# A change to a kernel

A Trainium2 kernel in raw Bass for eight cores. Each change is traced through the code before it is run; then its result is given, and at the end why.

## The inputs

From the reference program:

~~~python
kernel_name = 'mk_recurrent_d1_jaxref_1024_9c03bb'
def setup_inputs(seed: int = 0):
    np.random.seed(seed)
    _w = jnp.asarray
    def _L0_attn_setup():
        import jax, jax.numpy as jnp
        import numpy as np
        EMBED_DIM = 1024
        NUM_HEADS = 16
        HEAD_DIM = EMBED_DIM // NUM_HEADS
        BATCH = 2
        SEQ = 2048
        key = jax.random.key(seed)
        ks = jax.random.split(key, 9)
        f16 = jnp.float16
        def w(k):
            return (jax.random.normal(k, (EMBED_DIM, EMBED_DIM), dtype=jnp.float32) * 0.02).astype(f16)
        def b(k):
            return (jax.random.normal(k, (EMBED_DIM,), dtype=jnp.float32) * 0.02).astype(f16)
        hidden = (jax.random.normal(ks[0], (BATCH, SEQ, EMBED_DIM), dtype=jnp.float32) * 0.5).astype(f16)
        return {'hidden_states': hidden, 'wq': w(ks[1]), 'bq': b(ks[2]), 'wk': w(ks[3]), 'bk': b(ks[4]), 'wv': w(ks[5]), 'bv': b(ks[6]), 'wo': w(ks[7]), 'bo': b(ks[8])}
    _L0_attn_in = _L0_attn_setup()
    def _L0_ffn_setup():
        import jax, jax.numpy as jnp
        import numpy as np
        R = 64
        key = jax.random.key(seed)
        k1, k2, k3 = jax.random.split(key, 3)
        B, S, D_IN, D_OUT = (8, 4096, 1024, 1024)
        x = jax.random.normal(k1, (B, S, D_IN), dtype=jnp.float32)
        weight = jax.random.normal(k2, (D_OUT, D_IN), dtype=jnp.float32) * (1.0 / np.sqrt(D_IN))
        disha = jax.random.normal(k3, (R, D_OUT), dtype=jnp.float32) * 0.01
        return {'x': x, 'weight': weight, 'disha': disha}
    _L0_ffn_in = _L0_ffn_setup()
    _d = {
        "L0_attn_hidden_states": _L0_attn_in["hidden_states"],
        "L0_attn_wq": _L0_attn_in["wq"],
        "L0_attn_bq": _L0_attn_in["bq"],
        "L0_attn_wk": _L0_attn_in["wk"],
        "L0_attn_bk": _L0_attn_in["bk"],
        "L0_attn_wv": _L0_attn_in["wv"],
        "L0_attn_bv": _L0_attn_in["bv"],
        "L0_attn_wo": _L0_attn_in["wo"],
        "L0_attn_bo": _L0_attn_in["bo"],
        "L0_ffn_weight": _L0_ffn_in["weight"],
        "L0_ffn_disha": _L0_ffn_in["disha"],
    }
    _x0 = _d["L0_attn_hidden_states"]
    _d["L0_attn_hidden_states"] = jax.random.normal(jax.random.fold_in(jax.random.key(seed), 1), (8, 2048, 1024), dtype=_x0.dtype)
    del _x0
    return _d
~~~

## The kernel

This version passes the check below. Parts that the changes do not touch are left out, as marked.

~~~python
import numpy as np
import concourse.bass as bass
import concourse.mybir as mybir
from concourse.bass_utils import run_bass_kernel_spmd
from contextlib import ExitStack
F32 = mybir.dt.float32
F16 = mybir.dt.float16
AF = mybir.ActivationFunctionType
ALU = mybir.AluOpType
T, E, H, D = 2048, 1024, 16, 64
NP = 128
NTT = T // NP
ECH = E // NP
NTC = 4
NPAIR = H // 2
MM_US = 0.2155
EXP_SET = "natural_log_exp_and_others"
def batches():
    out, u = [], 0
    for tc in range(NTC):
        for p in range(NPAIR):
            for sc in range(0, 4 * tc + 4, 2):
                out.append((tc, p, [(u + i, sc + i, max(0, sc + i - 4 * tc) * NP) for i in range(2)]))
                u += 2
    return out
def fillers(tc):
    q = []
    n = 4 * (tc + 1)
    for p in range(1, NPAIR):
        q += [("K", tc, p), ("Q", tc, p)]
        if tc < 3:
            if 2 <= p <= 5:
                q.append(("T", n + p - 2))
            if p <= 4:
                q.append(("LN", n + p - 1))
        if tc == 0 and p >= 4:
            q += [("WEFF", 2 * p - 8), ("WEFF", 2 * p - 7)]
        if tc == 1 and p <= 4:
            q += [("WEFF", 2 * p + 6), ("WEFF", 2 * p + 7)]
        if (tc, p) in GATES:
            q.append(("GB",) + GATES[tc, p])
    if tc < 3:
        q += [("V", tt, h) for tt in range(n, n + 4) for h in range(2)]
        q += [("K", tc + 1, 0), ("Q", tc + 1, 0)]
        if (tc, 8) in GATES:
            q.append(("GB",) + GATES[tc, 8])
    else:
        q += [("GB", 14, 15), ("WO",), ("GAP", 40)]
        q += [("O", tt, h) for tt in range(12) for h in range(2)]
    return q
GATES = {(1, 5): (0, 1), (1, 8): (2, 3), (2, 2): (4, 5), (2, 5): (6, 7), (2, 8): (8, 9), (3, 3): (10, 11),
         (3, 7): (12, 13)}
WEIGHT = {"T": 2, "LN": 0, "WEFF": 0, "WO": 0, "GB": 4 * ECH}
BOUNDARY = 16
def weight(w):
    return w[1] if w[0] == "GAP" else WEIGHT.get(w[0], ECH)
def schedule():
    order, due, tiles = [], [], []
    now = [0.0]
    bs = batches()
    def later(us, *token):
        due.append((now[0] + us, len(due), token))
    burst = [False]
    def advance(us):
        now[0] += us
        for d in sorted(x for x in due if x[0] <= now[0]):
            if not (burst[0] and d[2][0] in ("LNR", "LNA", "XL")):
                due.remove(d)
                order.append(d[2])
    def tile(kind, *which):
        n = len(tiles)
        tiles.append((kind,) + which)
        return n
    def evict(n):
        kind = tiles[n][0]
        order.append(("EV", n) + tiles[n])
        if kind == "Q" and tiles[n][1] * 8 + tiles[n][2] + 3 < 32:
            order.append(("WQK", tiles[n][1] * 8 + tiles[n][2] + 3))
        if kind == "V" and tiles[n][1:] == (NTT - 1, 1):
            order.append(("BO",))
        if kind == "O":
            tt, h = tiles[n][1:]
            later(2.5, "ST", tt, h)
            if h == 1 and tt + 2 < 12:
                later(2.5, "XR", tt + 2)
            if (tt, h) == (3, 1):
                order.append(("XF",))
    def whole(kind, *which):
        n = tile(kind, *which)
        if kind == "T":
            order.append(("T", n) + which)
            advance(0.6)
        else:
            order.append(("MM", n, 0, ECH))
            advance(ECH * MM_US)
        evict(n)
    def ln(tt):
        order.append(("LNS", tt))
        later(2.5, "LNR", tt)
        later(4.0, "LNA", tt)
        if tt + 2 < NTT:
            later(5.5, "XL", tt + 2)
    for c in range(3):
        order.append(("WQK", c))
    order += [("LNS", 0), ("LNR", 0), ("LNS", 1), ("LNR", 1), ("LNA", 0)]
    for tt in range(4):
        n = tile("T", tt)
        order.append(("T", n, tt))
        evict(n)
        if tt < 2:
            order += [("LNS", tt + 2), ("LNR", tt + 2)]
        if tt < 3:
            order.append(("LNA", tt + 1))
        for h in range(2):
            whole("V", tt, h)
    for tt in (4, 5):
        order.append(("XL", tt))
    order += [("WL", 0), ("WL", 1)]
    whole("K", 0, 0)
    whole("Q", 0, 0)
    cur = [None, 0]
    def fill(q, count):
        done = 0
        while done < count and (q or cur[0] is not None):
            if cur[0] is None:
                w = q.pop(0)
                if w[0] == "LN":
                    ln(w[1])
                    continue
                if w[0] == "WEFF":
                    order.append(w)
                    if w[1] + 2 < 2 * ECH:
                        order.append(("WL", w[1] + 2))
                    continue
                if w[0] == "WO":
                    order.append(w)
                    continue
                if w[0] == "GAP":
                    done += w[1]
                    continue
                if w[0] == "T":
                    whole(*w)
                    done += 2
                    continue
                if w[0] == "GB":
                    order.append(("SILU",))
                    burst[0] = True
                    for tt in w[1:]:
                        for h in range(2):
                            whole("G", tt, h)
                    burst[0] = False
                    order.append(("EXP",))
                    done += 4 * ECH
                    continue
                cur[0], cur[1] = tile(*w), 0
            n, a = cur
            b = min(ECH, a + count - done)
            order.append(("MM", n, a, b))
            advance((b - a) * MM_US)
            done += b - a
            cur[1] = b
            if b == ECH:
                evict(n)
                cur[0] = None
        return done
    lag = []
    def values(b):
        tc, p, units = bs[b]
        order.append(("PV", b))
        advance(sum(2 * (512 - off) for _, _, off in units) / 2400)
        if units[1][1] == 4 * tc + 3:
            k = tc * 8 + p
            order.append(("LNK", k))
            if k < 31:
                later(2.2, "NRM", k)
            return True
        return False
    xb = [(tt, h) for tt in range(12, 16) for h in range(2)]
    for tc in range(NTC):
        q = fillers(tc)
        total = sum(weight(w) for w in q)
        columns = sum(1024 - u[0][2] - u[1][2] for c, _, u in bs if c == tc)
        seen = emitted = 0
        if tc == 3:
            order += [("XR", 0), ("XR", 1)]
        for b, (c, p, units) in enumerate(bs):
            if c != tc:
                continue
            if units[0][1] == 0:
                while p > 0 and any(w[0] in "KQ" and w[1:] == (tc, p) for w in q):
                    emitted += fill(q, ECH)
                if cur[0] is not None and tiles[cur[0]][0] in "KQ":
                    emitted += fill(q, ECH - cur[1])
            order += [("S", b), ("E", b, 0)]
            n = sum(512 - off for _, _, off in units)
            advance(n / 2400 + 0.2)
            lag.append(b)
            end = len(lag) > 2 and values(lag.pop(0))
            order.append(("E", b, 1))
            if tc == 3 and p >= 6 and units[0][1] % 4 == 2 and xb:
                order.append(("XB",) + xb.pop(0))
            seen += n
            want = max(total * seen // columns - emitted, BOUNDARY if end else 0)
            if want > 0:
                emitted += fill(q, want)
        emitted += fill(q, 10000)
    while lag:
        values(lag.pop(0))
    last = [tile("O", tt, h) for tt in range(12, 16) for h in range(2)]
    for n in last[:6]:
        order.append(("MM", n, 0, ECH - 1))
    order.append(("NRM", 31))
    for n in last[:6]:
        order.append(("MM", n, ECH - 1, ECH))
    for i, n in enumerate(last):
        if i >= 6:
            order.append(("MM", n, 0, ECH))
        order.append(("EV", n) + tiles[n])
        order.append(("ST",) + tiles[n][1:])
    advance(100.0)
    assert not due and not xb
    return order, tiles
def build_program():
    nc = bass.Bass("TRN2", target_bir_lowering=False)
    x_d = nc.dram_tensor("x", [T, E], F16, kind="ExternalInput").ap()
    wqk_d = nc.dram_tensor("wqk", [NPAIR, NP, 2 * ECH * NP], F16, kind="ExternalInput").ap()
    wv_d = nc.dram_tensor("wv", [2, NP, ECH, 512], F16, kind="ExternalInput").ap()
    wo_d = nc.dram_tensor("wo", [NP, ECH, E], F16, kind="ExternalInput").ap()
    wT_d = nc.dram_tensor("wT", [E, E], F32, kind="ExternalInput").ap()
    disha_d = nc.dram_tensor("disha", [64, E], F32, kind="ExternalInput").ap()
    bqk_d = nc.dram_tensor("bqk", [NP, 2 * ECH], F16, kind="ExternalInput").ap()
    bv_d = nc.dram_tensor("bv", [1, E], F16, kind="ExternalInput").ap()
    bo_d = nc.dram_tensor("bo", [1, E], F16, kind="ExternalInput").ap()
    tri_d = nc.dram_tensor("tri", [NP, NP], F16, kind="ExternalInput").ap()
    eye_d = nc.dram_tensor("eye", [NP, NP], F16, kind="ExternalInput").ap()
    out_d = nc.dram_tensor("out", [T, E], F32, kind="ExternalOutput").ap()
    base = (nc.sbuf_base + 31) // 32 * 32
    top = nc.sbuf_top
    used = 0
    def at(name, shape, dtype, off=None):
        nonlocal used
        per = int(np.prod(shape[1:])) * mybir.dt.size(dtype)
        if off is None:
            off = used
            used += (per + 31) // 32 * 32
        assert base + off + per <= top, (name, off, per, top - base)
        return nc.alloc_sbuf_tensor_at(name, shape, dtype, offset=base + off)
    KT = at("KT", [NP, ECH, T], F16)
    Vp = at("Vp", [NP, NTT, NPAIR, 192], F16)
    XG = at("XG", [NP, NTT + 1, ECH, NP], F16)
    o_QA = used
    QA = [at(f"QA{i}", [NP, ECH, 512], F16) for i in range(NTC - 1)]
# ... lines 253 to 255 left out
    wv = at("wv_sb", [NP, 2, ECH, 512], F16)
    wo = at("wo_sb", [NP, ECH, E], F16, o_weff)
    QA.append(at("QA3", [NP, ECH, 512], F16, o_wv))
    esb = [at(f"esb{i}", [NP, 512], F32, o_wv + 8192 + 2048 * i) for i in range(4)]
    o_wqk = used
    wqk = [at(f"wqk{i}", [NP, 2, ECH, NP], F16) for i in range(3)]
    o_PT = used
    PT = [at(f"PT{i}", [NP, 2, 512], F16) for i in range(6)]
    Rb = [at(f"Rb{i}", [NP, 512], F32) for i in range(2)]
    xin = [at(f"xin{i}", [NP, E], F16) for i in range(2)]
    o_xn = used
    xn = at("xn", [NP, E], F16)
    tmp = at("tmp", [NP, 512], F32, o_xn)
    tri = at("tri_sb", [NP, NP], F16)
    eye = at("eye_sb", [NP, NP], F16)
    o_bvo = used
    bvb = at("bvb", [NP, E], F16)
    bob = at("bob", [NP, E], F16, o_bvo)
# ... lines 274 to 288 left out
    ORDER, TILES = schedule()
    BS = batches()
    UNITS = [(u, tc, p, sc, off) for tc, p, units in BS for u, sc, off in units]
    masks = list(np.cumsum([1 if sc >= 4 * tc else 0 for _, tc, _, sc, _ in UNITS]))
    nth, seen = [], {}
    for t in TILES:
        nth.append(seen.get(t[0], 0))
        seen[t[0]] = nth[-1] + 1
    o_nth = {t[1:]: nth[n] for n, t in enumerate(TILES) if t[0] == "O"}
    tile_no = {t: n for n, t in enumerate(TILES)}
    def bank_of(n):
        k = n - (len(TILES) - 8)
        if k < 0 or k >= 6:
            return n % 2
        return (n % 2) if k < 2 else 2 + (k - 2)
    with ExitStack() as ctx:
        e = ctx.enter_context
        PSS = e(nc.psum_tensor("PSS", [NP, 4, 512], F32))
        PSO = e(nc.psum_tensor("PSO", [NP, 2, 512], F32))
        PSF = e(nc.psum_tensor("PSF", [NP, 2, 512], F32))
        sem = lambda n: e(nc.semaphore(n))
        s_eye, s_tri, s_bqk16, s_bv, s_bo, s_d2 = (sem(n) for n in ("s_eye", "s_tri", "s_bqk16", "s_bv", "s_bo", "s_d2"))
        s_wv = [sem(f"s_wv{i}") for i in range(2)]
        s_wo = sem("s_wo")
        s_wqk = [sem(f"s_wqk{i}") for i in range(3)]
        s_wt = [sem(f"s_wt{i}") for i in range(2)]
        s_xf = [sem(f"s_xf{i}") for i in range(4)]
        s_x = [sem(f"s_x{i}") for i in range(2)]
# ... lines 317 to 319 left out
        s_tile = sem("s_tile")
        s_ev = {k: sem(f"s_ev{k}") for k in "TVKQGO"}
        s_s, s_exp, s_mask, s_pv = sem("s_s"), sem("s_exp"), sem("s_mask"), sem("s_pv")
        s_lnl, s_rb, s_nrm = sem("s_lnl"), sem("s_rb"), sem("s_nrm")
        s_mul, s_add, s_addp, s_bog, s_xb = (sem(n) for n in ("s_mul", "s_add", "s_addp", "s_bog", "s_xb"))
        s_out = [sem(f"s_out{i}") for i in range(4)]
        s_outlast = sem("s_outlast")
        block = e(nc.Block())
        def ps(n):
            b = bank_of(n)
            return PSF[:, b, :] if b < 2 else PSS[:, b - 2, :]
        psT = [PSF.ap().bitcast(F16)[:, i, :] for i in range(2)]
        tri2 = bass.AP(tri.ap().tensor, tri.ap().offset, [list(tri.ap().ap[0]), [0, 2], [1, NP]])
        def out_buffer(m):
            return esb[m % 4] if m < 24 else elast[m - 24]
        def keys(tc, ec):
            return XG[:, 4 * tc + 1:4 * tc + 5, ec, :]
        @block.sync
        def sync_program(sp):
            sp.dma_start(out=xfirst[0][:], in_=x_d[0:NP, :]).then_inc(s_xf[0], 16)
            sp.dma_start(out=eye[:], in_=eye_d).then_inc(s_eye, 16)
            for tt in range(1, 3):
                sp.dma_start(out=xfirst[tt][:], in_=x_d[tt * NP:(tt + 1) * NP, :]).then_inc(s_xf[tt], 16)
            sp.dma_start(out=wv[:, 0], in_=wv_d[0]).then_inc(s_wv[0], 16)
            sp.dma_start(out=xfirst[3][:], in_=x_d[3 * NP:4 * NP, :]).then_inc(s_xf[3], 16)
            sp.dma_start(out=bvb[:], in_=bv_d.to_broadcast([NP, E])).then_inc(s_bv, 16)
            sp.dma_start(out=wv[:, 1], in_=wv_d[1]).then_inc(s_wv[1], 16)
            sp.dma_start(out=bqk16[:], in_=bqk_d).then_inc(s_bqk16, 16)
            sp.dma_start(out=tri[:], in_=tri_d).then_inc(s_tri, 16)
            for t in ORDER:
                if t[0] == "WQK":
                    c = t[1]
                    if c >= 3:
                        sp.wait_ge(s_tile, tile_no["Q", (c - 3) // 8, (c - 3) % 8] + 1)
                    sp.dma_start(out=wqk[c % 3][:], in_=wqk_d[c % 8].rearrange(
                        "p (a e o) -> p a e o", a=2, e=ECH)).then_inc(s_wqk[c % 3], 16)
                elif t[0] == "XL" and t[1] >= 4:
                    tt = t[1]
                    if tt >= 6:
                        sp.wait_ge(s_xn, tt - 1)
                    sp.dma_start(out=xin[tt % 2][:], in_=x_d[tt * NP:(tt + 1) * NP, :]).then_inc(s_x[tt % 2], 16)
                elif t[0] == "WL":
                    i, ec, h = t[1], t[1] // 2, t[1] % 2
# ... lines 363 to 369 left out
                elif t[0] == "BO":
                    sp.wait_ge(s_ev["V"], 2 * NTT)
                    sp.dma_start(out=bob[:], in_=bo_d.to_broadcast([NP, E])).then_inc(s_bo, 16)
                elif t[0] == "WO":
                    sp.wait_ge(s_tile, tile_no["G", NTT - 1, 1] + 1)
                    sp.dma_start(out=wo[:], in_=wo_d).then_inc(s_wo, 16)
                elif t[0] == "XR":
# ... lines 377 to 379 left out
                    else:
                        sp.wait_ge(s_add, 2 * tt - 2)
                    sp.dma_start(out=xin[tt % 2][:], in_=x_d[tt * NP:(tt + 1) * NP, :]).then_inc(s_x[tt % 2], 16)
                elif t[0] == "XF":
                    sp.wait_ge(s_tile, tile_no["O", 3, 1] + 1)
                    for i in range(4):
                        sp.dma_start(out=xlast[i][:], in_=x_d[(12 + i) * NP:(13 + i) * NP, :]).then_inc(s_xl, 16)
                elif t[0] == "ST":
                    _, tt, h = t
                    m = o_nth[tt, h]
                    if m >= 24 and m % 2 == 0:
                        sp.wait_ge(s_addp, (m - 24) // 2 + 1)
                    else:
                        sp.wait_ge(s_add, m + 1 if m < 24 else 24 + (m - 24) // 2 + 1)
                    sp.dma_start(out=out_d[tt * NP:(tt + 1) * NP, h * 512:(h + 1) * 512],
                                 in_=out_buffer(m)[:]).then_inc(s_out[m % 4] if m < 24 else s_outlast, 16)
            for i in range(4):
                sp.wait_ge(s_out[i], 16 * len(range(i, 24, 4)))
            sp.wait_ge(s_outlast, 16 * 8)
        @block.tensor
        def tensor_program(pe):
            pe.wait_ge(s_eye, 16)
            def bank_free(n):
                if n >= 2 and bank_of(n) < 2:
                    before = n - 2 if n < len(TILES) - 2 else n - 6
                    pe.wait_ge(s_ev[TILES[before][0]], nth[before] + 1)
            for t in ORDER:
                if t[0] == "T":
                    _, n, tt = t
                    pe.wait_ge(s_xn, tt + 1)
                    bank_free(n)
                    for j in range(ECH):
                        ins = pe.transpose(psT[n % 2][:, j * NP:(j + 1) * NP], xn[:, j * NP:(j + 1) * NP], eye[:])
                    ins.then_inc(s_tile, 1)
                elif t[0] == "MM":
                    _, n, a, b = t
                    kind, i, j = TILES[n]
                    if a == 0:
                        bank_free(n)
                        if kind == "V":
                            pe.wait_ge(s_ev["T"], i + 1)
                            pe.wait_ge(s_wv[j], 16)
                        elif kind in "KQ":
                            pe.wait_ge(s_ev["T"], 4 * i + 4)
                            pe.wait_ge(s_wqk[(8 * i + j) % 3], 16 * ((8 * i + j) // 3 + 1))
                        elif kind == "G":
                            pe.wait_ge(s_weff, 2 * ECH)
                        else:
                            pe.wait_ge(s_nrm, 8 * (i // 4) + 8 - (b < ECH and i >= 12))
                            pe.wait_ge(s_wo, 16)
                            if bank_of(n) >= 2:
                                pe.wait_ge(s_exp, len(UNITS))
                    elif kind == "O" and i >= 12:
                        pe.wait_ge(s_nrm, 32)
                    for ec in range(a, b):
                        if kind == "V":
# ... lines 436 to 445 left out
                    if b == ECH:
                        ins.then_inc(s_tile, 1)
                elif t[0] == "S":
                    tc, p, units = BS[t[1]]
                    if units[0][1] == 0:
                        pe.wait_ge(s_ev["K"], 8 * tc + p + 1)
                        pe.wait_ge(s_ev["Q"], 8 * tc + p + 1)
                    for i, (u, sc, off) in enumerate(units):
                        if u >= 2:
                            pe.wait_ge(s_exp, u - 1)
                        for h in range(2):
                            ins = pe.matmul(PSS[:, 2 * i + h, off:512],
# ... lines 458 to 460 left out
                elif t[0] == "PV":
                    tc, p, units = BS[t[1]]
                    for u, sc, off in units:
                        if sc >= 4 * tc:
                            pe.wait_ge(s_mask, int(masks[u]))
                        else:
                            pe.wait_ge(s_exp, u + 1)
                        if sc == 0 and u > 0:
                            pe.wait_ge(s_nrm, 8 * tc + p)
                        pe.wait_ge(s_ev["V"], 2 * sc + p // 4 + 1)
                        if u == 0:
                            pe.wait_ge(s_ones, 1)
                        first, last = sc == 0, sc == 4 * tc + 3
                        pe.matmul(PSO[:, 0, off:512], Vp[:, sc, p, 0:128], PT[u % 6][:, 0, off:512],
                                  start=first, stop=last)
                        pe.matmul(PSO[:, 1, off:512], Vp[:, sc, p, 64:192], PT[u % 6][:, 1, off:512],
                                  start=first, stop=last).then_inc(s_pv, 1)
        @block.vector
        def vector_program(dve):
            for t in ORDER:
                if t[0] == "LNS":
# ... lines 482 to 485 left out
                    else:
                        x = xin[tt % 2]
                        dve.wait_ge(s_x[tt % 2], 16 * (tt // 2 - 1))
                    if tt >= 2:
                        dve.wait_ge(s_mv, tt - 1)
# ... lines 491 to 496 left out
                elif t[0] == "LNA":
                    tt = t[1]
                    dve.wait_ge(s_rstd, tt + 1)
                    if tt >= 1:
                        dve.wait_ge(s_tile, tile_no["T", tt - 1] + 1)
                    x = xfirst[tt] if tt < 4 else xin[tt % 2]
                    dve.tensor_scalar(xn[:], x[:], mv[tt % 2][:, 0:1], rstd[tt % 2][:],
                                      ALU.subtract, ALU.mult).then_inc(s_xn, 1)
                elif t[0] == "WEFF":
                    ec, h = t[1] // 2, t[1] % 2
# ... lines 507 to 511 left out
                elif t[0] == "EV" and t[2] == "T" and t[3] >= 4:
                    _, n, _, tt = t
                    dve.wait_ge(s_tile, n + 1)
                    dve.tensor_copy(XG[:, tt + 1, :, :].rearrange("p a b -> p (a b)"), psT[n % 2]).then_inc(s_ev["T"], 1)
                elif t[0] == "EV" and t[2] == "V":
                    _, n, _, tt, h = t
                    if tt + h == 0:
                        dve.wait_ge(s_bv, 16)
                    dve.wait_ge(s_tile, n + 1)
                    v = Vp[:, tt, 4 * h:4 * h + 4, :]
                    v = bass.AP(v.tensor, v.offset, [list(v.ap[0]), [192, 4], [128, 2], [1, 64]])
                    dve.tensor_tensor(v, ps(n).rearrange("p (a b c) -> p a b c", a=4, b=2),
                                      bvb[:, h * 512:(h + 1) * 512].rearrange("p (a b c) -> p a b c", a=4, b=2),
                                      ALU.add).then_inc(s_ev["V"], 1)
                elif t[0] == "EV" and t[2] in "KQ":
                    _, n, kind, tc, p = t
                    if kind == "K" and tc + p == 0:
                        dve.wait_ge(s_bqk16, 16)
                        dve.tensor_copy(bqk[:], bqk16[:]).then_inc(s_cst, 1)
                        dve.wait_ge(s_cst, 1)
                    dve.wait_ge(s_tile, n + 1)
                    if kind == "K":
                        dve.tensor_scalar(KT[:, p, tc * 512:(tc + 1) * 512], ps(n), bqk[:, p:p + 1], None,
                                          ALU.add).then_inc(s_ev["K"], 1)
                    else:
                        if tc == 2 and p == 0:
                            dve.wait_ge(s_weff, 2 * ECH)
                        dve.tensor_scalar(QA[tc][:, p, :], ps(n), bqk[:, 8 + p:9 + p], None,
                                          ALU.add).then_inc(s_ev["Q"], 1)
                elif t[0] == "EV" and t[2] == "O":
                    _, n, _, tt, h = t
                    m = nth[n]
                    c = slice(h * 512, (h + 1) * 512)
                    g = XG[:, tt, 4 * h:4 * h + 4, :].rearrange("p a b -> p (a b)")
                    dve.wait_ge(s_tile, n + 1)
                    dve.wait_ge(s_ev["G"], 2 * tt + h + 1)
                    if m < 24:
                        if m == 0:
                            dve.wait_ge(s_bo, 16)
                        else:
                            dve.wait_ge(s_add, m)
                        dve.tensor_tensor(tmp[:], ps(n), bob[:, c], ALU.add).then_inc(s_ev["O"], 1)
                        dve.wait_ge(s_ev["O"], m + 1)
                        dve.tensor_tensor(tmp[:], tmp[:], g, ALU.mult).then_inc(s_mul, 1)
                        dve.wait_ge(s_mul, m + 1)
                        dve.wait_ge(s_x[tt % 2], 16 * (6 + tt // 2 + 1))
                        if m >= 4:
                            dve.wait_ge(s_out[m % 4], 16 * (m // 4))
                        dve.tensor_tensor(esb[m % 4][:], tmp[:], xin[tt % 2][:, c], ALU.add).then_inc(s_add, 1)
                    else:
                        if m == 30:
                            dve.wait_ge(s_addp, 1)
                            dve.wait_ge(s_add, 25)
                        t_m = tlast[(m - 24) % 6]
                        dve.tensor_tensor(t_m[:], ps(n), g, ALU.mult).then_inc(s_ev["O"], 1)
                        if m % 2 == 1:
                            dve.wait_ge(s_ev["O"], m + 1)
                            dve.wait_ge(s_xb, m - 23)
                            dve.tensor_tensor(out_buffer(m)[:], out_buffer(m)[:], t_m[:], ALU.add).then_inc(s_add, 1)
                elif t[0] == "NRM":
                    k = t[1]
                    tc, p = k // 8, k % 8
                    dve.wait_ge(s_rb, k + 1)
                    dve.tensor_tensor(QA[tc][0:64, p, :], PSO[0:64, 0, :], Rb[k % 2][0:64, :], ALU.mult)
                    dve.tensor_tensor(QA[tc][64:128, p, :], PSO[64:128, 1, :], Rb[k % 2][64:128, :],
                                      ALU.mult).then_inc(s_nrm, 1)
        @block.scalar
        def scalar_program(act):
            act.preload_act_table_set(EXP_SET)
            act.wait_ge(s_cst0, 1)
            for t in ORDER:
                if t[0] == "LNR":
                    tt = t[1]
                    act.wait_ge(s_mv, tt + 1)
                    if tt >= 2:
                        act.wait_ge(s_xn, tt - 1)
                    act.activation(lnv[tt % 2][:], mv[tt % 2][:, 1:2], AF.Ln, bias=epsc[:]).then_inc(s_ln, 1)
                    act.wait_ge(s_ln, tt + 1)
                    act.activation(rstd[tt % 2][:], lnv[tt % 2][:], AF.Exp, scale=-0.5).then_inc(s_rstd, 1)
                elif t[0] == "SILU":
                    act.preload_act_table(AF.Silu)
                elif t[0] == "EXP":
                    act.preload_act_table_set(EXP_SET)
                elif t[0] == "EV" and t[2] == "G":
                    _, n, _, tt, h = t
                    act.wait_ge(s_tile, n + 1)
                    g = XG[:, tt, 4 * h:4 * h + 4, :].rearrange("p a b -> p (a b)")
                    act.activation(g, ps(n), AF.Silu).then_inc(s_ev["G"], 1)
                elif t[0] == "EV" and t[2] == "T" and t[3] < 4:
                    _, n, _, tt = t
                    act.wait_ge(s_tile, n + 1)
                    act.activation(XG[:, tt + 1, :, :].rearrange("p a b -> p (a b)"), psT[n % 2],
                                   AF.Copy).then_inc(s_ev["T"], 1)
                elif t[0] == "E":
                    tc, p, units = BS[t[1]]
# ... lines 607 to 612 left out
                elif t[0] == "LNK":
# ... lines 614 to 618 left out
                    R = Rb[k % 2]
                    act.activation(R[0:64, :], PSO[64:128, 0, :], AF.Ln)
                    act.activation(R[64:128, :], PSO[0:64, 1, :], AF.Ln).then_inc(s_lnl, 1)
                    act.wait_ge(s_lnl, k + 1)
                    act.activation(R[:], R[:], AF.Exp, scale=-1.0).then_inc(s_rb, 1)
        @block.gpsimd
        def gpsimd_program(pool):
# ... lines 626 to 629 left out
            for t in ORDER:
                if t[0] == "S":
                    tc, p, units = BS[t[1]]
                    for u, sc, off in units:
                        if sc >= 4 * tc:
                            pool.wait_ge(s_exp, u + 1)
                            a = PT[u % 6][:, :, off:off + NP]
                            pool.tensor_tensor(a, a, tri2, ALU.mult).then_inc(s_mask, 1)
                elif t[0] == "XB":
                    _, tt, h = t
                    m = o_nth[tt, h]
                    c = slice(h * 512, (h + 1) * 512)
                    if m == 24:
                        pool.wait_ge(s_bo, 16)
                        pool.wait_ge(s_xl, 64)
                        pool.wait_ge(s_tile, tile_no["Q", 3, 7] + 1)
                    if m == 30:
                        pool.wait_ge(s_tile, tile_no["O", 7, 1] + 1)
                    pool.wait_ge(s_ev["G"], 2 * tt + h + 1)
                    g = XG[:, tt, 4 * h:4 * h + 4, :].rearrange("p a b -> p (a b)")
                    pool.tensor_tensor(out_buffer(m)[:], bob[:, c], g, ALU.mult).then_inc(s_bog, 1)
                    pool.wait_ge(s_bog, m - 23)
                    pool.tensor_tensor(out_buffer(m)[:], out_buffer(m)[:], xlast[tt - 12][:, c],
                                       ALU.add).then_inc(s_xb, 1)
                elif t[0] == "EV" and t[2] == "O":
                    _, n, _, tt, h = t
                    m = nth[n]
                    if m >= 24 and m % 2 == 0:
                        pool.wait_ge(s_ev["O"], m + 1)
                        pool.tensor_tensor(out_buffer(m)[:], out_buffer(m)[:], tlast[(m - 24) % 6][:],
                                           ALU.add).then_inc(s_addp, 1)
    return nc
def make_inputs(inputs):
    f16 = np.float16
    x = np.asarray(inputs["L0_attn_hidden_states"])
    wq = np.asarray(inputs["L0_attn_wq"])
    wk = np.asarray(inputs["L0_attn_wk"])
    wv = np.asarray(inputs["L0_attn_wv"])
# ... lines 668 to 673 left out
    disha = np.asarray(inputs["L0_ffn_disha"])
    def by_pair(a):
        return a.reshape(NPAIR, NP, ECH, NP).transpose(0, 3, 2, 1)
    def by_row(a):
        return np.ascontiguousarray(a.reshape(E, ECH, NP).transpose(2, 1, 0))
    common = dict(
        wqk=np.ascontiguousarray(np.stack([by_pair(wk), by_pair(wq)], axis=2)).reshape(NPAIR, NP, 2 * ECH * NP),
        wv=np.ascontiguousarray(by_row(wv).reshape(NP, ECH, 2, 512).transpose(2, 0, 1, 3)), wo=by_row(wo),
# ... lines 682 to 689 left out
    return [dict(x=np.ascontiguousarray(x[b]), **common) for b in range(8)]
def kernel(**inputs):
    in_maps = make_inputs(inputs)
    nc = build_program()
    res = run_bass_kernel_spmd(nc, in_maps, core_ids=list(range(8)))
    return np.stack([res.results[b]["out"] for b in range(8)], axis=0)
~~~

## The check

Each version is built for the chip and then run in the instruction-level simulator with its race detector on. The run must end, and the outputs must be finite and agree with the reference within bounds. A version can fail by a data race, a semaphore race, a deadlock, NaN or inf, wrong values, a read of memory that it has not written, or a refusal by the build. The simulator fills memory that was never written with NaN and refuses most reads of bytes that still belong to an earlier tile.

## Change 1, to the kernel above

~~~diff
--- before.py
+++ after.py
@@ -24,43 +24,33 @@
                 u += 2
     return out
 def fillers(tc):
-    q = []
-    n = 4 * (tc + 1)
-    for p in range(1, NPAIR):
-        q += [("K", tc, p), ("Q", tc, p)]
-        if tc < 3:
-            if 2 <= p <= 5:
-                q.append(("T", n + p - 2))
-            if p <= 4:
-                q.append(("LN", n + p - 1))
-        if tc == 0 and p >= 4:
-            q += [("WEFF", 2 * p - 8), ("WEFF", 2 * p - 7)]
-        if tc == 1 and p <= 4:
-            q += [("WEFF", 2 * p + 6), ("WEFF", 2 * p + 7)]
-        if (tc, p) in GATES:
-            q.append(("GB",) + GATES[tc, p])
-    if tc < 3:
-        q += [("V", tt, h) for tt in range(n, n + 4) for h in range(2)]
-        q += [("K", tc + 1, 0), ("Q", tc + 1, 0)]
-        if (tc, 8) in GATES:
-            q.append(("GB",) + GATES[tc, 8])
-    else:
-        q += [("GB", 14, 15), ("WO",), ("GAP", 40)]
-        q += [("O", tt, h) for tt in range(12) for h in range(2)]
+    n = 4 * tc
+    K = [[("K", t, p), ("Q", t, p)] for t in (tc, tc + 1) for p in range(NPAIR)]
+    v0, v1 = ([("V", tt, h) for tt in range(n, n + 4)] for h in range(2))
+    if tc == 3:
+        o = [("O", tt, h) for tt in range(12) for h in range(2)]
+        return [v0 + K[2][:1], K[2][1:] + K[3] + K[4][:1], K[4][1:] + K[5] + K[6] + K[7] + v1[:1], v1[1:3],
+                v1[3:] + o[:4], o[4:11], o[11:18], o[18:]]
+    q = [K[1] if tc == 0 else v0, K[2] + v1[:1], K[3] + v1[1:2], K[4] + v1[2:], K[5], K[6], K[7], K[8] + K[9]]
+    for i in range(4):
+        q[i].append(("LN", n + 4 + i))
+        q[i + 1].insert(1, ("T", n + 4 + i))
+    for i in range(16):
+        if i // 2 == 4 * tc + (i // 2) % 4:
+            q[(4 if tc == 0 else 0) + i // 2 % 4].append(("WEFF", i))
     return q
-GATES = {(1, 5): (0, 1), (1, 8): (2, 3), (2, 2): (4, 5), (2, 5): (6, 7), (2, 8): (8, 9), (3, 3): (10, 11),
-         (3, 7): (12, 13)}
-WEIGHT = {"T": 2, "LN": 0, "WEFF": 0, "WO": 0, "GB": 4 * ECH}
-BOUNDARY = 16
+GATES = {(1, 5): (0, 1), (1, 6): (2, 3), (1, 7): (4, 5), (2, 2): (6, 7), (2, 7): (8, 9), (3, 0): (10, 11),
+         (3, 2): (12, 13), (3, 3): (14, 15)}
+WEIGHT = {"T": 2, "LN": 0, "WEFF": 0}
 def weight(w):
-    return w[1] if w[0] == "GAP" else WEIGHT.get(w[0], ECH)
+    return WEIGHT.get(w[0], ECH)
 def schedule():
     order, due, tiles = [], [], []
     now = [0.0]
+    burst = [False]
     bs = batches()
     def later(us, *token):
         due.append((now[0] + us, len(due), token))
-    burst = [False]
     def advance(us):
         now[0] += us
         for d in sorted(x for x in due if x[0] <= now[0]):
@@ -80,9 +70,11 @@
             order.append(("BO",))
         if kind == "O":
             tt, h = tiles[n][1:]
-            later(2.5, "ST", tt, h)
+            wait = max([0.0] + [x[0] - now[0] for x in due if x[2][0] == "NRM"])
+            later(wait, "OM", n, tt, h)
+            later(wait + 2.2, "ST", tt, h)
             if h == 1 and tt + 2 < 12:
-                later(2.5, "XR", tt + 2)
+                later(wait + 2.2, "XR", tt + 2)
             if (tt, h) == (3, 1):
                 order.append(("XF",))
     def whole(kind, *which):
@@ -100,22 +92,17 @@
         later(4.0, "LNA", tt)
         if tt + 2 < NTT:
             later(5.5, "XL", tt + 2)
-    for c in range(3):
-        order.append(("WQK", c))
-    order += [("LNS", 0), ("LNR", 0), ("LNS", 1), ("LNR", 1), ("LNA", 0)]
+    order += [("LNS", 0), ("LNR", 0), ("LNA", 0), ("LNS", 1), ("LNR", 1), ("LNS", 2), ("LNR", 2)]
     for tt in range(4):
-        n = tile("T", tt)
-        order.append(("T", n, tt))
-        evict(n)
-        if tt < 2:
-            order += [("LNS", tt + 2), ("LNR", tt + 2)]
+        whole("T", tt)
         if tt < 3:
             order.append(("LNA", tt + 1))
-        for h in range(2):
-            whole("V", tt, h)
-    for tt in (4, 5):
-        order.append(("XL", tt))
-    order += [("WL", 0), ("WL", 1)]
+        if tt == 0:
+            order += [("LNS", 3), ("LNR", 3)]
+        if tt > 0:
+            whole("V", tt - 1, 0)
+    whole("V", 3, 0)
+    order += [("XL", 4), ("XL", 5), ("WL", 0), ("WL", 1)]
     whole("K", 0, 0)
     whole("Q", 0, 0)
     cur = [None, 0]
@@ -132,25 +119,9 @@
                     if w[1] + 2 < 2 * ECH:
                         order.append(("WL", w[1] + 2))
                     continue
-                if w[0] == "WO":
-                    order.append(w)
-                    continue
-                if w[0] == "GAP":
-                    done += w[1]
-                    continue
                 if w[0] == "T":
                     whole(*w)
                     done += 2
-                    continue
-                if w[0] == "GB":
-                    order.append(("SILU",))
-                    burst[0] = True
-                    for tt in w[1:]:
-                        for h in range(2):
-                            whole("G", tt, h)
-                    burst[0] = False
-                    order.append(("EXP",))
-                    done += 4 * ECH
                     continue
                 cur[0], cur[1] = tile(*w), 0
             n, a = cur
@@ -163,6 +134,23 @@
                 evict(n)
                 cur[0] = None
         return done
+    def gate(tts):
+        done = fill([], ECH)
+        order.append(("SILU",))
+        burst[0] = True
+        for tt in tts:
+            for h in range(2):
+                whole("G", tt, h)
+        burst[0] = False
+        order.append(("EXP",))
+        if tts == (14, 15):
+            order.append(("WO",))
+        return done
+    def needed(q, want):
+        done = 0
+        while any(w in q for w in want) or (cur[0] is not None and tiles[cur[0]] in want):
+            done += fill(q, ECH - cur[1] if cur[0] is not None else ECH)
+        return done
     lag = []
     def values(b):
         tc, p, units = bs[b]
@@ -172,52 +160,68 @@
             k = tc * 8 + p
             order.append(("LNK", k))
             if k < 31:
-                later(2.2, "NRM", k)
-            return True
-        return False
+                later(2.3, "NRM", k)
+            return tc, p
+        return None
     xb = [(tt, h) for tt in range(12, 16) for h in range(2)]
+    q, over = [], 0
     for tc in range(NTC):
-        q = fillers(tc)
-        total = sum(weight(w) for w in q)
-        columns = sum(1024 - u[0][2] - u[1][2] for c, _, u in bs if c == tc)
-        seen = emitted = 0
         if tc == 3:
             order += [("XR", 0), ("XR", 1)]
-        for b, (c, p, units) in enumerate(bs):
-            if c != tc:
-                continue
-            if units[0][1] == 0:
-                while p > 0 and any(w[0] in "KQ" and w[1:] == (tc, p) for w in q):
-                    emitted += fill(q, ECH)
-                if cur[0] is not None and tiles[cur[0]][0] in "KQ":
-                    emitted += fill(q, ECH - cur[1])
-            order += [("S", b), ("E", b, 0)]
-            n = sum(512 - off for _, _, off in units)
-            advance(n / 2400 + 0.2)
-            lag.append(b)
-            end = len(lag) > 2 and values(lag.pop(0))
-            order.append(("E", b, 1))
-            if tc == 3 and p >= 6 and units[0][1] % 4 == 2 and xb:
-                order.append(("XB",) + xb.pop(0))
-            seen += n
-            want = max(total * seen // columns - emitted, BOUNDARY if end else 0)
-            if want > 0:
-                emitted += fill(q, want)
-        emitted += fill(q, 10000)
-    while lag:
-        values(lag.pop(0))
+        slots = fillers(tc)
+        for p in range(NPAIR):
+            mine = [b for b, x in enumerate(bs) if x[:2] == (tc, p)]
+            over += needed(q, [("K", tc, p), ("Q", tc, p)])
+            q += slots[p]
+            quota = sum(weight(w) for w in slots[p]) - over
+            act = [sum(0.22 + 2 * (512 - off) * 0.83e-3 for _, _, off in bs[b][2]) for b in mine]
+            own = [sum(3 * (512 - off) / 2400 for _, _, off in bs[b][2]) + 0.2 for b in mine]
+            before = (tc, p - 1) if p else (tc - 1, 7)
+            if before not in GATES and before[0] >= 0:
+                act[1] += 2.0
+            level = (sum(own) + max(quota, 0) * MM_US) / sum(act)
+            share = [max(0.0, level * a - o) / MM_US for a, o in zip(act, own)]
+            scale = max(quota, 0) / sum(share)
+            due_by, emitted = 0.0, 0
+            for i, b in enumerate(mine):
+                units = bs[b][2]
+                order.extend([("S", b), ("E", b, 0)])
+                advance(sum(512 - off for _, _, off in units) / 2400 + 0.2)
+                lag.append(b)
+                end = None
+                if len(lag) > 2:
+                    c, r, old = bs[lag[0]]
+                    for u, sc, _ in old:
+                        emitted += needed(q, [("V", sc, r // 4)])
+                    end = values(lag.pop(0))
+                order.append(("E", b, 1))
+                if tc == 3 and p >= 6 and units[0][1] in ((2, 6, 10, 14) if p == 6 else (0, 2, 6, 8)):
+                    order.append(("XB",) + xb.pop(0))
+                if end in GATES:
+                    emitted += gate(GATES[end])
+                due_by += share[i] * scale
+                want = int(due_by + 0.5) - emitted
+                if want > 0:
+                    emitted += fill(q, want)
+            over = emitted - quota
+    fill(q, 10000)
+    assert not q
     last = [tile("O", tt, h) for tt in range(12, 16) for h in range(2)]
-    for n in last[:6]:
+    values(lag.pop(0))
+    for n in last[:2]:
+        order.append(("MM", n, 0, ECH - 1))
+    values(lag.pop(0))
+    for n in last[2:4]:
         order.append(("MM", n, 0, ECH - 1))
     order.append(("NRM", 31))
-    for n in last[:6]:
+    advance(100.0)
+    for n in last[:4]:
         order.append(("MM", n, ECH - 1, ECH))
     for i, n in enumerate(last):
-        if i >= 6:
+        if i >= 4:
             order.append(("MM", n, 0, ECH))
         order.append(("EV", n) + tiles[n])
         order.append(("ST",) + tiles[n][1:])
-    advance(100.0)
     assert not due and not xb
     return order, tiles
 def build_program():
@@ -263,9 +267,7 @@
     PT = [at(f"PT{i}", [NP, 2, 512], F16) for i in range(6)]
     Rb = [at(f"Rb{i}", [NP, 512], F32) for i in range(2)]
     xin = [at(f"xin{i}", [NP, E], F16) for i in range(2)]
-    o_xn = used
     xn = at("xn", [NP, E], F16)
-    tmp = at("tmp", [NP, 512], F32, o_xn)
     tri = at("tri_sb", [NP, NP], F16)
     eye = at("eye_sb", [NP, NP], F16)
     o_bvo = used
@@ -295,6 +297,8 @@
         nth.append(seen.get(t[0], 0))
         seen[t[0]] = nth[-1] + 1
     o_nth = {t[1:]: nth[n] for n, t in enumerate(TILES) if t[0] == "O"}
+    BY_DVE = [27, 31]
+    BY_POOL = [24, 25, 26, 28, 29, 30]
     tile_no = {t: n for n, t in enumerate(TILES)}
     def bank_of(n):
         k = n - (len(TILES) - 8)
@@ -343,14 +347,17 @@
             sp.dma_start(out=wv[:, 0], in_=wv_d[0]).then_inc(s_wv[0], 16)
             sp.dma_start(out=xfirst[3][:], in_=x_d[3 * NP:4 * NP, :]).then_inc(s_xf[3], 16)
             sp.dma_start(out=bvb[:], in_=bv_d.to_broadcast([NP, E])).then_inc(s_bv, 16)
-            sp.dma_start(out=wv[:, 1], in_=wv_d[1]).then_inc(s_wv[1], 16)
             sp.dma_start(out=bqk16[:], in_=bqk_d).then_inc(s_bqk16, 16)
             sp.dma_start(out=tri[:], in_=tri_d).then_inc(s_tri, 16)
+            for c in range(3):
+                sp.dma_start(out=wqk[c][:], in_=wqk_d[c].rearrange(
+                    "p (a e o) -> p a e o", a=2, e=ECH)).then_inc(s_wqk[c], 16)
+                if c == 1:
+                    sp.dma_start(out=wv[:, 1], in_=wv_d[1]).then_inc(s_wv[1], 16)
             for t in ORDER:
                 if t[0] == "WQK":
                     c = t[1]
-                    if c >= 3:
-                        sp.wait_ge(s_tile, tile_no["Q", (c - 3) // 8, (c - 3) % 8] + 1)
+                    sp.wait_ge(s_tile, tile_no["Q", (c - 3) // 8, (c - 3) % 8] + 1)
                     sp.dma_start(out=wqk[c % 3][:], in_=wqk_d[c % 8].rearrange(
                         "p (a e o) -> p a e o", a=2, e=ECH)).then_inc(s_wqk[c % 3], 16)
                 elif t[0] == "XL" and t[1] >= 4:
@@ -387,10 +394,12 @@
                 elif t[0] == "ST":
                     _, tt, h = t
                     m = o_nth[tt, h]
-                    if m >= 24 and m % 2 == 0:
-                        sp.wait_ge(s_addp, (m - 24) // 2 + 1)
+                    if m < 24:
+                        sp.wait_ge(s_add, m + 1)
+                    elif m in BY_DVE:
+                        sp.wait_ge(s_add, 24 + BY_DVE.index(m) + 1)
                     else:
-                        sp.wait_ge(s_add, m + 1 if m < 24 else 24 + (m - 24) // 2 + 1)
+                        sp.wait_ge(s_addp, BY_POOL.index(m) + 1)
                     sp.dma_start(out=out_d[tt * NP:(tt + 1) * NP, h * 512:(h + 1) * 512],
                                  in_=out_buffer(m)[:]).then_inc(s_out[m % 4] if m < 24 else s_outlast, 16)
             for i in range(4):
@@ -425,7 +434,7 @@
                         elif kind == "G":
                             pe.wait_ge(s_weff, 2 * ECH)
                         else:
-                            pe.wait_ge(s_nrm, 8 * (i // 4) + 8 - (b < ECH and i >= 12))
+                            pe.wait_ge(s_nrm, 8 * (i // 4) + 8 - (b < ECH))
                             pe.wait_ge(s_wo, 16)
                             if bank_of(n) >= 2:
                                 pe.wait_ge(s_exp, len(UNITS))
@@ -467,7 +476,7 @@
                             pe.wait_ge(s_exp, u + 1)
                         if sc == 0 and u > 0:
                             pe.wait_ge(s_nrm, 8 * tc + p)
-                        pe.wait_ge(s_ev["V"], 2 * sc + p // 4 + 1)
+                        pe.wait_ge(s_ev["V"], nth[tile_no["V", sc, p // 4]] + 1)
                         if u == 0:
                             pe.wait_ge(s_ones, 1)
                         first, last = sc == 0, sc == 4 * tc + 3
@@ -548,26 +557,28 @@
                     if m < 24:
                         if m == 0:
                             dve.wait_ge(s_bo, 16)
-                        else:
-                            dve.wait_ge(s_add, m)
-                        dve.tensor_tensor(tmp[:], ps(n), bob[:, c], ALU.add).then_inc(s_ev["O"], 1)
-                        dve.wait_ge(s_ev["O"], m + 1)
-                        dve.tensor_tensor(tmp[:], tmp[:], g, ALU.mult).then_inc(s_mul, 1)
-                        dve.wait_ge(s_mul, m + 1)
-                        dve.wait_ge(s_x[tt % 2], 16 * (6 + tt // 2 + 1))
                         if m >= 4:
                             dve.wait_ge(s_out[m % 4], 16 * (m // 4))
-                        dve.tensor_tensor(esb[m % 4][:], tmp[:], xin[tt % 2][:, c], ALU.add).then_inc(s_add, 1)
+                        dve.tensor_tensor(esb[m % 4][:], ps(n), bob[:, c], ALU.add).then_inc(s_ev["O"], 1)
                     else:
                         if m == 30:
-                            dve.wait_ge(s_addp, 1)
-                            dve.wait_ge(s_add, 25)
+                            dve.wait_ge(s_addp, 2)
                         t_m = tlast[(m - 24) % 6]
                         dve.tensor_tensor(t_m[:], ps(n), g, ALU.mult).then_inc(s_ev["O"], 1)
-                        if m % 2 == 1:
+                        if m in BY_DVE:
                             dve.wait_ge(s_ev["O"], m + 1)
                             dve.wait_ge(s_xb, m - 23)
                             dve.tensor_tensor(out_buffer(m)[:], out_buffer(m)[:], t_m[:], ALU.add).then_inc(s_add, 1)
+                elif t[0] == "OM":
+                    _, n, tt, h = t
+                    m = nth[n]
+                    c = slice(h * 512, (h + 1) * 512)
+                    g = XG[:, tt, 4 * h:4 * h + 4, :].rearrange("p a b -> p (a b)")
+                    dve.wait_ge(s_ev["O"], m + 1)
+                    dve.tensor_tensor(esb[m % 4][:], esb[m % 4][:], g, ALU.mult).then_inc(s_mul, 1)
+                    dve.wait_ge(s_mul, m + 1)
+                    dve.wait_ge(s_x[tt % 2], 16 * (6 + tt // 2 + 1))
+                    dve.tensor_tensor(esb[m % 4][:], esb[m % 4][:], xin[tt % 2][:, c], ALU.add).then_inc(s_add, 1)
                 elif t[0] == "NRM":
                     k = t[1]
                     tc, p = k // 8, k % 8
@@ -654,7 +665,7 @@
                 elif t[0] == "EV" and t[2] == "O":
                     _, n, _, tt, h = t
                     m = nth[n]
-                    if m >= 24 and m % 2 == 0:
+                    if m in BY_POOL:
                         pool.wait_ge(s_ev["O"], m + 1)
                         pool.tensor_tensor(out_buffer(m)[:], out_buffer(m)[:], tlast[(m - 24) % 6][:],
                                            ALU.add).then_inc(s_addp, 1)
~~~

### Trace

1. Diff, in order:
   - `fillers`: per-pair slots; V is split into h=0 (`v0`) and h=1 (`v1`).
   - `GATES`, `WEIGHT`: new gate positions; GB, WO and GAP weights go.
   - `evict`: adds an `OM` token; ST and XR come later.
   - Prologue: T, LN and V reordered; the WQK 0–2 tokens go.
   - `fill`, `gate`, `needed`, main loop: new order of MM, G, PV and XB.
   - Tail: four O tiles split instead of six.
   - Memory: `tmp` removed.
   - `BY_DVE`, `BY_POOL`: counts of s_add and s_addp.
   - Sync: wqk 0–2 loaded up front.
   - PE: O wait is `- (b < ECH)`; the PV wait on V uses `nth`.
   - DVE: O eviction split into EV and OM on `esb`.
   - Pool: `m in BY_POOL`.

2. Prologue. The order is LNS0, LNR0, LNA0, LNS1, LNR1, LNS2, LNR2, T0, EV, LNA1, LNS3. `mv[0]` is rewritten by LNS2 only after LNA0 has been issued, and `mv[1]` by LNS3 after LNA1. LNR2 on ScalarE waits `s_xn` >= 1, which LNA0 gives. LNS bodies are partly left out, so only the order is judged. LNA1 waits for T0's `s_tile`, which protects `xn`. No cycle appears.

3. The wqk loads. Chunks 0–2 each raise their own semaphore to 16. K(0,0) waits `16 * (0 // 3 + 1)` = 16. Token c=3 waits for Q(0,0)'s tile, which was the last reader of `wqk[0]`. The counts agree.

4. PV's V count. `nth` follows the order of TILES, and DVE evicts V in that order. For sc=0, p=4, `nth[tile_no["V",0,1]]+1` covers exactly that tile. `needed(q, [("V", sc, r // 4)])` puts the tile ahead of the PV. Closed by `emitted += needed(...)`.

5. Do the gates destroy xT that is still wanted? G(tt) writes XG[tt], which holds xT of tt-1. Gate (12,13) after pair (3,2) writes XG[12] and XG[13], that is xT 11 and 12. `keys(3)` is XG[13:17]. Slot 2 of tc=3 ends with K/Q up to pair 7 and then V(12,1), and `gate` first finishes the current tile by `fill([], ECH)`. Gate (14,15) after (3,3) overwrites xT13 and xT14, whose V(13,1) and V(14,1) are in slot 3; V(15,1) reads XG[16], which is never overwritten. The plan holds for XG.

6. V's other operand is `wv`. The layout lines are unchanged: `QA.append(at("QA3", [NP, ECH, 512], F16, o_wv))` and `esb` at `o_wv + 8192`. The definition of `o_wv` is among the left-out lines 253–255; its name and the two 8192-byte halves match `wv`, of size 2·8·512·2 = 16384 bytes. On that basis QA3[:, p, :] (1024 bytes) is the very bytes of wv[:, 0, p, :], since wv's row [512] F16 is also 1024 bytes.

7. When is wv[:,0] last read, and when is QA3 first written? In the old fillers for tc=2, `("V", tt, h) for tt in range(n, n+4)` with n=12 preceded `("K", 3, 0), ("Q", 3, 0)`, so every V came first. In the new code, tc=2 slot 7 is `K[8] + K[9]`: K(3,0), Q(3,0), K(3,1), Q(3,1). V(12..15, 0) are `v0` in slot 0 of tc=3, where n = 12. `needed(q, [K(3,0), Q(3,0)])` runs before `q += slots[0]`. Hence on every schedule Q(3,0) precedes V(12,0), and Q(3,1), queued ahead, does too.

8. Does a wait hold the Q eviction back? The DVE branch waits `s_tile` n+1, and only for `tc == 2 and p == 0` does it wait for `s_weff`. It then writes `QA[tc][:, p, :]`. Nothing waits for V(15,0). So Q(3,0) overwrites wv[:,0,0,:] and Q(3,1) overwrites wv[:,0,1,:] while four V tiles have yet to use them.

9. Is the Q(3,1) write at least ordered against V(12,0)'s read? Take the tile number of V(12,0) as n; Q(3,1) is n-1 and K(3,1) is n-2. `bank_free(n)` waits for tile n-2, that is `s_ev["K"]` >= 26. V(12,0) then waits `s_ev["T"]` >= 13 and `s_wv[0]`. The S of pair (3,0) waits `s_ev["Q"]` >= 25, which covers Q(3,0) but not the 26th increment, Q(3,1). The PV between them waits on mask, exp and older V counts, none of which follows the 26th Q.

10. Could a gate put other tiles between them? Gate (2,7) is emitted on batch i=1 of pair (3,0), since i=0 pops the second-last batch of (2,7). For i=0: act is 2.14 and own 1.48; the sums are about 15.85 and 10.88; the quota is 5 tiles, 40 matmuls, 8.62 us. The level is about 1.23 and the share about (2.63 − 1.48)/0.2155 ≈ 5 matmuls. If the carried `over` is near zero, V(12,0) starts at i=0 directly after Q(3,1) and includes ec=1. PE's read of wv[:,0,1,:] and DVE's write of QA3[:,1,:] are then joined by no semaphore. The Trainium skill's overview says that the engines run in parallel and synchronize only through semaphores, and that unsynced concurrent access to one memory is a hazard. The exact MM lines 436–445 are left out, but a V tile must read wv[:, j] over ec 0–7.

11. Even where timing orders them, V(12..15,0) would find Q activations in place of its weights in at least two of eight chunks. So the overlay is a fault even then.

12. O path. EV m writes `esb[m%4]` after `s_out[m%4]` >= 16·(m//4); OM m waits `s_ev["O"]` and `s_mul`, and ST waits `s_add` m+1. OM is due at most 2.3 us after EV, and m+4 comes several us later, so no cycle arises. `esb` overlays wv[:,1]; O tiles follow V(15,1), and the first EV waits `s_bo`, which follows 32 V evictions. Closed.

13. Tail. `tlast[0]` is reused by m=30 and `tlast[1]` by m=31; `s_addp` >= 2 covers m=24 and 25. BY_DVE gives `s_add` 25 and 26, BY_POOL 1 to 6. XB emits 4 + 4 = 8 tokens, so `assert not xb` holds.

14. Split O tiles with i<12 skip the second `s_nrm` wait, but the PVs of (3,0) already waited `s_nrm` >= 24. That closes.

15. Weighing. The overlay fault is certain, and the unordered pair Q(3,1) eviction against V(12,0) is met first, during the run, before any output is compared. The forecast is a data race on wv/QA3.

Verdict before the run: it fails with a data race (chance of passing: 6 in 100).

### Result

The version deadlocked.

~~~text
DeadlockException: Deadlock detected!
simulate(): machine quiescent with 5 timeline(s) still parked — deadlock:
  Core 0: PE waits for DVE, DVE waits for PE.
  Core 0: PE is stuck at I-525 (EventSemaphore, just before kernel.py:421): s_xn (Sem128) is 4 and must be >= 5. DVE I-4639 (TensorScalarPtr, kernel.py:512) would add 1, but comes 4 instructions after I-4635, where DVE is stuck; 11 more instructions would add to it.
  Core 0: DVE is stuck at I-4635 (EventSemaphore, just before kernel.py:524): s_tile (Sem130) is 13 and must be >= 14. PE I-534 (Matmult, kernel.py:421) would add 1, but comes 9 instructions after I-525, where PE is stuck; 162 more instructions would add to it.
  Core 0: ACT is stuck at I-5378 (EventSemaphore, just before kernel.py:622): s_s (Sem137) is 8 and must be >= 9. PE I-561 (Matmult, kernel.py:466) would add 1, but comes 36 instructions after I-525, where PE is stuck; 311 more instructions would add to it.
  Core 0: PL is stuck at I-6656 (EventSemaphore, just before kernel.py:648): s_exp (Sem138) is 8 and must be >= 9. ACT I-5380 (Activation, kernel.py:622) would add 1, but comes 2 instructions after I-5378, where ACT is stuck; 311 more instructions would add to it.
  Core 0: SP is stuck at I-138 (EventSemaphore, just before kernel.py:361): s_tile (Sem130) is 13 and must be >= 15. PE I-534 (Matmult, kernel.py:421) would add 1, but comes 9 instructions after I-525, where PE is stuck; 162 more instructions would add to it.
~~~

## Trying a fix

PE waits for `s_xn` >= 5, the LNA of tt=4; DVE waits for `s_tile` >= 14, the eviction of tile 13. Counting tiles (eight in the prologue, then K and Q of pairs 0 and 1, then K(0,2)) makes tile 13 T(4). DVE's LNA(4) stands behind that eviction, so each waits for the other. `later(4.0, "LNA", tt)` starts when LN(4) is popped; `q[i + 1].insert(1, ("T", n + 4 + i))` leaves one weighted tile between, 8 × 0.2155 = 1.724 us. That insertion set it off. A repair must put LNA ahead of T in ORDER; waiting in `fill` covers every T. Step 7's overlay is a second fault: V(12..15,0) must precede Q(3,0), so they move behind T(15), into slots 5 and 6 of tc=2.

~~~diff
--- before.py
+++ after.py
@@ -30,7 +30,10 @@
     if tc == 3:
         o = [("O", tt, h) for tt in range(12) for h in range(2)]
-        return [v0 + K[2][:1], K[2][1:] + K[3] + K[4][:1], K[4][1:] + K[5] + K[6] + K[7] + v1[:1], v1[1:3],
+        return [K[2][:1], K[2][1:] + K[3] + K[4][:1], K[4][1:] + K[5] + K[6] + K[7] + v1[:1], v1[1:3],
                 v1[3:] + o[:4], o[4:11], o[11:18], o[18:]]
     q = [K[1] if tc == 0 else v0, K[2] + v1[:1], K[3] + v1[1:2], K[4] + v1[2:], K[5], K[6], K[7], K[8] + K[9]]
+    if tc == 2:
+        q[5] += [("V", 12, 0), ("V", 13, 0)]
+        q[6] += [("V", 14, 0), ("V", 15, 0)]
     for i in range(4):
         q[i].append(("LN", n + 4 + i))
@@ -121,4 +124,6 @@
                     continue
                 if w[0] == "T":
+                    while ("LNA", w[1]) in [d[2] for d in due]:
+                        advance(0.1)
                     whole(*w)
                     done += 2
~~~

Every LNA now precedes its T in ORDER, and Q(3,0)'s eviction waits for a tile later than V(15,0). The added `advance` only emits queued tokens earlier, each still behind the token it depends on. Slot 0 of tc=3 shrinks to one tile, but gate (2,7) there still leaves NRM(23) its time. The remaining risk is a fault hidden behind the early deadlock, in the O path or the tail, or in a left-out line. Chance of passing: 74 in 100.

The patched version passed the check.

The pass confirms that with the wait in `fill` the deadlock is gone; neither hunk was run alone, so no run shows the overlay fault, and the patched version was not run on a chip. The patch cures the fault and gives up the four V tiles' place in tc=3. "covers every T" is false: the prologue calls `whole("T", tt)` itself, after each LNA. "A repair must put LNA ahead of T" is stricter than needed: LNA ahead of T's eviction on VectorE is enough to break this cycle. The 1.724 us is the filler tile alone: 0.68 us of attention and T's own `advance(0.6)` also pass before the eviction is placed, about 3.0 us in all, still short of 4.0. `later(5.5, "XL", tt + 2)` still precedes LNS by modelled time only.

## Why change 1 failed

The rule, from the code, is that each engine issues its tokens in `ORDER`, so from tile 4 on, where VectorE evicts T, a tile's LNA must precede its T's eviction. In the earlier kernel two tiles (3.45 us) plus attention separated LN from T; that protection was modelled time only. A chip would likely hang too (not run): the Trainium skill's TensorE page gives VectorE a strict FIFO and lets TensorE pull only LDWEIGHTS ahead.

The trace in hindsight. Step 1 reduced the `fillers` hunk to slots and the V split, and no step visited `q[i + 1].insert(1, ("T", n + 4 + i))`. Step 2 checked LNA against T only in the prologue, where the tokens are written out; for tiles 4 and up, LNA's place was left to the `later` clock unexamined. Comparing the 4.0 us delay with all the modelled time up to T's eviction, then reading that eviction and LNA as one DVE queue, would have shown the cycle.

Step 15's "met first" and its forecast of a data race are therefore false: T(4) falls in the second pair, long before tc=3. Step 1's "ST and XR come later" is also not general: with no NRM pending, `wait` is 0 and 2.2 us replaces 2.5 us; this has no part in the deadlock.

The overlay of steps 6–11 rests on `QA.append(at("QA3", [NP, ECH, 512], F16, o_wv))` and on a left-out definition of `o_wv`. Its order argument holds on the printed lines, but the failing run stopped before it. The patched version puts V(12..15,0) before K and Q of tc=3, as the earlier kernel did.

To carry over. When a generated order places one token by modelled time and its consumer by list position, count the time between them and check that every in-order engine meets the producer before anything waiting on the consumer.
